# Scratch output of the ScalarE sum-of-squares step in the memory phase's query normalisation

A Trainium2 kernel in raw Bass, reviewed for correctness before it was run.

## The reference

~~~python
import numpy as np
import jax
import jax.numpy as jnp
def _softmax(x, axis=-1):
    return jax.nn.softmax(x, axis=axis)
def _gelu(x):
    return jax.nn.gelu(x, approximate=True)
def _silu(x):
    return jax.nn.silu(x)
def _sigmoid(x):
    return jax.nn.sigmoid(x)
def _layernorm(x, axis=-1, eps=1e-05):
    m = jnp.mean(x, axis=axis, keepdims=True)
    v = jnp.var(x, axis=axis, keepdims=True)
    return (x - m) / jnp.sqrt(v + eps)
def _scatter_add(tgt, idx, src, axis=0):
    return tgt.at[idx].add(src)
def _segment_sum(src, seg, n):
    return jax.ops.segment_sum(src, seg, n)
kernel_name = 'mk_early_fusion_d1_tok_img512_r4_1567cb'
def setup_inputs(seed: int=0):
    np.random.seed(seed)
    _w = jnp.asarray
    def _rec_inputs():
        import jax
        import jax.numpy as jnp
        _rk = jax.random.key(seed)
        x = 7.57192e-06 + 1.00007 * jax.random.normal(jax.random.fold_in(_rk, 1), (64, 3, 224, 224), jnp.float32)
        txt = -1.28643e-11 + 0.999988 * jax.random.normal(jax.random.fold_in(_rk, 2), (64, 32, 128), jnp.float32)
        return (x, txt)
    x, txt = _rec_inputs()
    def _L0_tok_setup():
        import jax, jax.numpy as jnp
        import numpy as np
        DEPTH = 4
        HEADS = 8
        DIM = 128
        HID = 256
        P = 16
        IMG = 224
        GRID = IMG // P
        NPATCH = GRID * GRID
        NTOK = NPATCH + 1
        BATCH = 64
        EPS = 1e-05
        def layernorm(x, w, b):
            mu = jnp.mean(x, axis=-1, keepdims=True)
            var = jnp.mean(jnp.square(x - mu), axis=-1, keepdims=True)
            return (x - mu) * jax.lax.rsqrt(var + EPS) * w + b
        key = jax.random.key(seed)
        ks = jax.random.split(key, 12)
        s = 0.02
        inp = {'x': jax.random.normal(ks[0], (BATCH, 3, IMG, IMG), jnp.float32), 'conv_w': jax.random.normal(ks[1], (3 * P * P, DIM), jnp.float32) * s, 'conv_b': jnp.zeros((DIM,), jnp.float32), 'cls_token': jax.random.normal(ks[2], (1, 1, DIM), jnp.float32) * s, 'pos_embed': jax.random.normal(ks[3], (1, NTOK, DIM), jnp.float32) * s, 'ln1_w': jnp.ones((DEPTH, DIM), jnp.float32), 'ln1_b': jnp.zeros((DEPTH, DIM), jnp.float32), 'qkv_w': jax.random.normal(ks[4], (DEPTH, DIM, 3 * DIM), jnp.float32) * s, 'qkv_b': jnp.zeros((DEPTH, 3 * DIM), jnp.float32), 'proj_w': jax.random.normal(ks[5], (DEPTH, DIM, DIM), jnp.float32) * s, 'proj_b': jnp.zeros((DEPTH, DIM), jnp.float32), 'ln2_w': jnp.ones((DEPTH, DIM), jnp.float32), 'ln2_b': jnp.zeros((DEPTH, DIM), jnp.float32), 'fc1_w': jax.random.normal(ks[6], (DEPTH, DIM, HID), jnp.float32) * s, 'fc1_b': jnp.zeros((DEPTH, HID), jnp.float32), 'fc2_w': jax.random.normal(ks[7], (DEPTH, HID, DIM), jnp.float32) * s, 'fc2_b': jnp.zeros((DEPTH, DIM), jnp.float32), 'norm_w': jnp.ones((DIM,), jnp.float32), 'norm_b': jnp.zeros((DIM,), jnp.float32)}
        return inp
    _L0_tok_all = _L0_tok_setup()
    _L0_tok_in = {k: v for k, v in _L0_tok_all.items() if k in ('conv_w', 'conv_b', 'cls_token', 'pos_embed', 'ln1_w', 'ln1_b', 'qkv_w', 'qkv_b', 'proj_w', 'proj_b', 'ln2_w', 'ln2_b', 'fc1_w', 'fc1_b', 'fc2_w', 'fc2_b', 'norm_w', 'norm_b')}
    del _L0_tok_all
    def _L0_attn_setup():
        import jax, jax.numpy as jnp
        import numpy as np
        from jax import lax
        B, L, D = (8, 512, 128)
        def _mlp(x, w1, w2):
            return x + jax.nn.gelu(x @ w1, approximate=False) @ w2
        def _l2norm(t):
            n = jnp.linalg.norm(t, axis=-1, keepdims=True)
            return t / jnp.maximum(n, 1e-12)
        def _forward(x, conv_w, conv_b, q_w, mem_w1, mem_w2, eta_w1, eta_w2, alpha_w1, alpha_w2):
            xc = lax.conv_general_dilated(jnp.transpose(x, (0, 2, 1)), conv_w, window_strides=(1,), padding=[(3, 0)], feature_group_count=D, dimension_numbers=('NCH', 'OIH', 'NCH')) + conv_b[None, :, None]
            xc = jnp.transpose(xc, (0, 2, 1))
            q = _l2norm(xc @ q_w.T)
            eta_mean = jax.nn.sigmoid(_mlp(xc, eta_w1, eta_w2)).mean(axis=(0, 2))
            alpha_mean = jax.nn.sigmoid(_mlp(xc, alpha_w1, alpha_w2)).mean(axis=(0, 2))
            def step(carry, inp):
                w1, w2 = carry
                q_t, a_t, e_t = inp
                o_t = _mlp(q_t, w1, w2)
                new_w1 = w1 * a_t - e_t * 0.01
                new_w2 = w2 * a_t - e_t * 0.01
                return ((new_w1, new_w2), o_t)
            qs = jnp.transpose(q, (1, 0, 2))
            (_, _), outs = lax.scan(step, (mem_w1, mem_w2), (qs, alpha_mean, eta_mean))
            return jnp.transpose(outs, (1, 0, 2))
        key = jax.random.key(seed)
        ks = jax.random.split(key, 12)
        s = 0.02
        return {'x': jax.random.normal(ks[0], (B, L, D), jnp.float32), 'conv_w': jax.random.normal(ks[1], (D, 1, 4), jnp.float32) * s, 'conv_b': jax.random.normal(ks[2], (D,), jnp.float32) * s, 'q_w': jax.random.normal(ks[3], (D, D), jnp.float32) * s, 'mem_w1': jax.random.normal(ks[4], (D, D), jnp.float32) * s, 'mem_w2': jax.random.normal(ks[5], (D, D), jnp.float32) * s, 'eta_w1': jax.random.normal(ks[6], (D, D), jnp.float32) * s, 'eta_w2': jax.random.normal(ks[7], (D, D), jnp.float32) * s, 'alpha_w1': jax.random.normal(ks[8], (D, D), jnp.float32) * s, 'alpha_w2': jax.random.normal(ks[9], (D, D), jnp.float32) * s}
    _L0_attn_all = _L0_attn_setup()
    _L0_attn_in = {k: v for k, v in _L0_attn_all.items() if k in ('conv_w', 'conv_b', 'q_w', 'mem_w1', 'mem_w2', 'eta_w1', 'eta_w2', 'alpha_w1', 'alpha_w2')}
    del _L0_attn_all
    def _L0_ffn_setup():
        import jax, jax.numpy as jnp
        import numpy as np
        D, H, E, B, S = (128, 512, 16, 8, 2048)
        MAX_GROUP_SIZE = 1024
        MIN_CAPACITY = 8
        CAPACITY_FACTOR = 1.0
        def _group_dims(num_tokens, num_experts):
            num_groups = -(-num_tokens // MAX_GROUP_SIZE)
            while num_tokens % num_groups != 0 or num_groups % num_experts != 0:
                num_groups += 1
            return (num_tokens // num_groups, num_groups)
        key = jax.random.key(seed)
        ks = jax.random.split(key, 6)
        s = 0.02
        return {'x': jax.random.normal(ks[0], (B, S, D), jnp.float32), 'gate_w': jax.random.normal(ks[1], (D, E), jnp.float32) * s, 'w1': jax.random.normal(ks[2], (E, D, H), jnp.float32) * s, 'b1': jnp.zeros((E, H), jnp.float32), 'w2': jax.random.normal(ks[3], (E, H, D), jnp.float32) * s, 'b2': jnp.zeros((E, D), jnp.float32), 'sw1': jax.random.normal(ks[4], (D, H), jnp.float32) * s, 'sb1': jnp.zeros((H,), jnp.float32), 'sw2': jax.random.normal(ks[5], (H, D), jnp.float32) * s, 'sb2': jnp.zeros((D,), jnp.float32)}
    _L0_ffn_all = _L0_ffn_setup()
    _L0_ffn_in = {k: v for k, v in _L0_ffn_all.items() if k in ('gate_w', 'w1', 'b1', 'w2', 'b2', 'sw1', 'sb1', 'sw2', 'sb2')}
    del _L0_ffn_all
    return {'x': x, 'txt': txt, 'L0_tok_conv_w': _L0_tok_in['conv_w'], 'L0_tok_conv_b': _L0_tok_in['conv_b'], 'L0_tok_cls_token': _L0_tok_in['cls_token'], 'L0_tok_pos_embed': _L0_tok_in['pos_embed'], 'L0_tok_ln1_w': _L0_tok_in['ln1_w'], 'L0_tok_ln1_b': _L0_tok_in['ln1_b'], 'L0_tok_qkv_w': _L0_tok_in['qkv_w'], 'L0_tok_qkv_b': _L0_tok_in['qkv_b'], 'L0_tok_proj_w': _L0_tok_in['proj_w'], 'L0_tok_proj_b': _L0_tok_in['proj_b'], 'L0_tok_ln2_w': _L0_tok_in['ln2_w'], 'L0_tok_ln2_b': _L0_tok_in['ln2_b'], 'L0_tok_fc1_w': _L0_tok_in['fc1_w'], 'L0_tok_fc1_b': _L0_tok_in['fc1_b'], 'L0_tok_fc2_w': _L0_tok_in['fc2_w'], 'L0_tok_fc2_b': _L0_tok_in['fc2_b'], 'L0_tok_norm_w': _L0_tok_in['norm_w'], 'L0_tok_norm_b': _L0_tok_in['norm_b'], 'L0_attn_conv_w': _L0_attn_in['conv_w'], 'L0_attn_conv_b': _L0_attn_in['conv_b'], 'L0_attn_q_w': _L0_attn_in['q_w'], 'L0_attn_mem_w1': _L0_attn_in['mem_w1'], 'L0_attn_mem_w2': _L0_attn_in['mem_w2'], 'L0_attn_eta_w1': _L0_attn_in['eta_w1'], 'L0_attn_eta_w2': _L0_attn_in['eta_w2'], 'L0_attn_alpha_w1': _L0_attn_in['alpha_w1'], 'L0_attn_alpha_w2': _L0_attn_in['alpha_w2'], 'L0_ffn_gate_w': _L0_ffn_in['gate_w'], 'L0_ffn_w1': _L0_ffn_in['w1'], 'L0_ffn_b1': _L0_ffn_in['b1'], 'L0_ffn_w2': _L0_ffn_in['w2'], 'L0_ffn_b2': _L0_ffn_in['b2'], 'L0_ffn_sw1': _L0_ffn_in['sw1'], 'L0_ffn_sb1': _L0_ffn_in['sb1'], 'L0_ffn_sw2': _L0_ffn_in['sw2'], 'L0_ffn_sb2': _L0_ffn_in['sb2']}
def reference(x, txt, L0_tok_conv_w, L0_tok_conv_b, L0_tok_cls_token, L0_tok_pos_embed, L0_tok_ln1_w, L0_tok_ln1_b, L0_tok_qkv_w, L0_tok_qkv_b, L0_tok_proj_w, L0_tok_proj_b, L0_tok_ln2_w, L0_tok_ln2_b, L0_tok_fc1_w, L0_tok_fc1_b, L0_tok_fc2_w, L0_tok_fc2_b, L0_tok_norm_w, L0_tok_norm_b, L0_attn_conv_w, L0_attn_conv_b, L0_attn_q_w, L0_attn_mem_w1, L0_attn_mem_w2, L0_attn_eta_w1, L0_attn_eta_w2, L0_attn_alpha_w1, L0_attn_alpha_w2, L0_ffn_gate_w, L0_ffn_w1, L0_ffn_b1, L0_ffn_w2, L0_ffn_b2, L0_ffn_sw1, L0_ffn_sb1, L0_ffn_sw2, L0_ffn_sb2):
    import jax
    import jax.numpy as jnp
    def _L0_tok_ref(x, conv_w, conv_b, cls_token, pos_embed, ln1_w, ln1_b, qkv_w, qkv_b, proj_w, proj_b, ln2_w, ln2_b, fc1_w, fc1_b, fc2_w, fc2_b, norm_w, norm_b):
        import jax, jax.numpy as jnp
        import numpy as np
        DEPTH = 4
        HEADS = 8
        DIM = 128
        HID = 256
        P = 16
        IMG = 224
        GRID = IMG // P
        NPATCH = GRID * GRID
        NTOK = NPATCH + 1
        BATCH = 64
        EPS = 1e-05
        def layernorm(x, w, b):
            mu = jnp.mean(x, axis=-1, keepdims=True)
            var = jnp.mean(jnp.square(x - mu), axis=-1, keepdims=True)
            return (x - mu) * jax.lax.rsqrt(var + EPS) * w + b
        B = x.shape[0]
        hd = DIM // HEADS
        scale = hd ** (-0.5)
        patches = x.reshape(B, 3, GRID, P, GRID, P)
        patches = patches.transpose(0, 2, 4, 1, 3, 5).reshape(B, NPATCH, 3 * P * P)
        tok = patches @ conv_w + conv_b
        cls = jnp.broadcast_to(cls_token, (B, 1, DIM))
        h = jnp.concatenate([cls, tok], axis=1) + pos_embed
        for i in range(DEPTH):
            y = layernorm(h, ln1_w[i], ln1_b[i])
            qkv = (y @ qkv_w[i] + qkv_b[i]).reshape(B, NTOK, 3, HEADS, hd)
            qkv = qkv.transpose(2, 0, 3, 1, 4)
            q, k, v = (qkv[0], qkv[1], qkv[2])
            attn = jax.nn.softmax(jnp.einsum('bhnd,bhmd->bhnm', q, k) * scale, axis=-1)
            o = jnp.einsum('bhnm,bhmd->bhnd', attn, v)
            o = o.transpose(0, 2, 1, 3).reshape(B, NTOK, DIM)
            h = h + (o @ proj_w[i] + proj_b[i])
            y = layernorm(h, ln2_w[i], ln2_b[i])
            y = jax.nn.gelu(y @ fc1_w[i] + fc1_b[i], approximate=False)
            h = h + (y @ fc2_w[i] + fc2_b[i])
        return layernorm(h, norm_w, norm_b)
    def _L0_attn_ref(x, conv_w, conv_b, q_w, mem_w1, mem_w2, eta_w1, eta_w2, alpha_w1, alpha_w2):
        import jax, jax.numpy as jnp
        import numpy as np
        from jax import lax
        B, L, D = (8, 512, 128)
        def _mlp(x, w1, w2):
            return x + jax.nn.gelu(x @ w1, approximate=False) @ w2
        def _l2norm(t):
            n = jnp.linalg.norm(t, axis=-1, keepdims=True)
            return t / jnp.maximum(n, 1e-12)
        def _forward(x, conv_w, conv_b, q_w, mem_w1, mem_w2, eta_w1, eta_w2, alpha_w1, alpha_w2):
            xc = lax.conv_general_dilated(jnp.transpose(x, (0, 2, 1)), conv_w, window_strides=(1,), padding=[(3, 0)], feature_group_count=D, dimension_numbers=('NCH', 'OIH', 'NCH')) + conv_b[None, :, None]
            xc = jnp.transpose(xc, (0, 2, 1))
            q = _l2norm(xc @ q_w.T)
            eta_mean = jax.nn.sigmoid(_mlp(xc, eta_w1, eta_w2)).mean(axis=(0, 2))
            alpha_mean = jax.nn.sigmoid(_mlp(xc, alpha_w1, alpha_w2)).mean(axis=(0, 2))
            def step(carry, inp):
                w1, w2 = carry
                q_t, a_t, e_t = inp
                o_t = _mlp(q_t, w1, w2)
                new_w1 = w1 * a_t - e_t * 0.01
                new_w2 = w2 * a_t - e_t * 0.01
                return ((new_w1, new_w2), o_t)
            qs = jnp.transpose(q, (1, 0, 2))
            (_, _), outs = lax.scan(step, (mem_w1, mem_w2), (qs, alpha_mean, eta_mean))
            return jnp.transpose(outs, (1, 0, 2))
        return _forward(x, conv_w, conv_b, q_w, mem_w1, mem_w2, eta_w1, eta_w2, alpha_w1, alpha_w2)
    def _L0_ffn_ref(x, gate_w, w1, b1, w2, b2, sw1, sb1, sw2, sb2):
        import jax, jax.numpy as jnp
        import numpy as np
        D, H, E, B, S = (128, 512, 16, 8, 2048)
        MAX_GROUP_SIZE = 1024
        MIN_CAPACITY = 8
        CAPACITY_FACTOR = 1.0
        def _group_dims(num_tokens, num_experts):
            num_groups = -(-num_tokens // MAX_GROUP_SIZE)
            while num_tokens % num_groups != 0 or num_groups % num_experts != 0:
                num_groups += 1
            return (num_tokens // num_groups, num_groups)
        Bn, Sn, Dn = x.shape
        En = gate_w.shape[1]
        T = Bn * Sn
        group_size, num_groups = _group_dims(T, En)
        cap = max(int(round(CAPACITY_FACTOR * group_size * num_groups / En)), MIN_CAPACITY)
        xg = x.reshape(num_groups, group_size, Dn)
        logits = jnp.einsum('gsd,de->gse', xg, gate_w)
        probs = jax.nn.softmax(logits, axis=-1)
        flat_probs = probs.transpose(2, 0, 1).reshape(En, T)
        scores, tok_idx = jax.lax.top_k(flat_probs, cap)
        xf = x.reshape(T, Dn)
        toks = xf[tok_idx]
        h = jax.nn.gelu(jnp.einsum('ecd,edh->ech', toks, w1) + b1[:, None, :])
        y = jnp.einsum('ech,ehd->ecd', h, w2) + b2[:, None, :]
        y = y * scores[..., None]
        routed = jnp.zeros_like(xf).at[tok_idx.reshape(-1)].add(y.reshape(-1, Dn))
        shared = jax.nn.gelu(xf @ sw1 + sb1) @ sw2 + sb2
        out = (routed + shared).reshape(Bn, Sn, Dn)
        return out
    h = _L0_tok_ref(x, L0_tok_conv_w, L0_tok_conv_b, L0_tok_cls_token, L0_tok_pos_embed, L0_tok_ln1_w, L0_tok_ln1_b, L0_tok_qkv_w, L0_tok_qkv_b, L0_tok_proj_w, L0_tok_proj_b, L0_tok_ln2_w, L0_tok_ln2_b, L0_tok_fc1_w, L0_tok_fc1_b, L0_tok_fc2_w, L0_tok_fc2_b, L0_tok_norm_w, L0_tok_norm_b)
    h = jnp.concatenate([h, txt], axis=1)
    h = h + _L0_attn_ref(_layernorm(h, axis=-1), L0_attn_conv_w, L0_attn_conv_b, L0_attn_q_w, L0_attn_mem_w1, L0_attn_mem_w2, L0_attn_eta_w1, L0_attn_eta_w2, L0_attn_alpha_w1, L0_attn_alpha_w2)
    h = h + _L0_ffn_ref(_layernorm(h, axis=-1), L0_ffn_gate_w, L0_ffn_w1, L0_ffn_b1, L0_ffn_w2, L0_ffn_b2, L0_ffn_sw1, L0_ffn_sb1, L0_ffn_sw2, L0_ffn_sb2)
    return h
_drawn_inputs = setup_inputs
def setup_inputs(seed=0):
    import zlib
    import numpy as np
    out = dict(_drawn_inputs(seed))
    spreads = {'L0_tok_conv_b': (0.0, 0.1),
     'L0_tok_ln1_w': (1.0, 0.6),
     'L0_tok_ln1_b': (0.0, 0.524),
     'L0_tok_qkv_b': (0.0, 0.1),
     'L0_tok_proj_b': (0.0, 0.1),
     'L0_tok_ln2_w': (1.0, 0.6),
     'L0_tok_ln2_b': (0.0, 0.724),
     'L0_tok_fc1_b': (0.0, 0.1),
     'L0_tok_fc2_b': (0.0, 0.1),
     'L0_tok_norm_w': (1.0, 0.2),
     'L0_tok_norm_b': (0.0, 0.1),
     'L0_ffn_b1': (0.0, 0.8),
     'L0_ffn_b2': (0.0, 0.8),
     'L0_ffn_sb1': (0.0, 0.367),
     'L0_ffn_sb2': (0.0, 0.1)}
    factors = {'L0_tok_cls_token': 24.262,
     'L0_attn_mem_w1': 35.831,
     'L0_attn_mem_w2': 39.837,
     'L0_attn_eta_w1': 200.0,
     'L0_attn_eta_w2': 200.0,
     'L0_attn_alpha_w1': 200.0,
     'L0_attn_alpha_w2': 200.0,
     'L0_ffn_gate_w': 5.728,
     'L0_ffn_w1': 8.0,
     'L0_ffn_w2': 8.0}
    for name, (base, spread) in spreads.items():
        noise = np.random.default_rng([zlib.crc32(name.encode()), seed]).standard_normal(out[name].shape)
        drawn = base * np.exp(spread * noise) if base else spread * noise
        out[name] = jnp.asarray(drawn.astype(out[name].dtype))
    for name, factor in factors.items():
        out[name] = (out[name] * factor).astype(out[name].dtype)
    return out
~~~

## The kernel before

This version failed with a data race:

~~~text
RaceCondition: Single-core race (core 0)
WRITE(y_junk) without proper synchronization with prior op WRITE(y_junk) which is Activation instruction #2657, but this WRITE is only synchronized with Activation instructions through #2656.
Prior Instruction I-35721 : ACT Activation wait:S[y_q]>=1 out=[dt.float32@y_junk_set:[[128, 115], [1, 128]], dt.float32@y_ss_set:[[4, 115], [1, 1]]] in=[dt.float32@y_Q0_set:[[512, 115], [1, 128]], 0, 1, 0] func=ActivationFunctionType.Square 
Current Instruction I-35722 : ACT Activation out=[dt.float32@y_junk_set:[[128, 115], [1, 128]], dt.float32@y_ss_set+1:[[4, 115], [1, 1]]] in=[dt.float32@y_Q0_set+128:[[512, 115], [1, 128]], 0, 1, 0] func=ActivationFunctionType.Square 
~~~

Parts that the change does not touch are left out, as marked.

~~~python
from contextlib import ExitStack
import concourse.bass as bass
from concourse import mybir
F32 = mybir.dt.float32
BF16 = mybir.dt.bfloat16
I32 = mybir.dt.int32
U32 = mybir.dt.uint32
ALU = mybir.AluOpType
ACT = mybir.ActivationFunctionType
AX = mybir.AxisListType
B, D, HEADS, HD = 64, 128, 8, 16
DEPTH, HID = 4, 256
NTOK = 197
TC = 99
TB = 2 * TC
PAIRS = B // 2
PW = 2 * TB
KC = 3 * 16 * 16 // 128
TXT = 32
L = NTOK + TXT
T = B * L
EPS = 1e-5
SPLIT = 6 * HD
# ... lines 24 to 52 left out
class Sems:
    def __init__(self, nc, ctx, names):
        self.nc, self.all = nc, {}
        for n in names.split():
            self.all[n] = ctx.enter_context(nc.semaphore(n))
# ... lines 58 to 79 left out
def patch_phase(nc, g, A):
    NB = 4
    with ExitStack() as ctx:
        s = Sems(nc, ctx, "p_const p_add " + " ".join(f"p_x{u} p_mm{u} p_h{u}" for u in range(NB)))
        xb = ctx.enter_context(nc.sbuf_tensor("xpatch", [128, NB, KC, TB], F32))
        wc = ctx.enter_context(nc.sbuf_tensor("conv_w", [128, KC, D], F32))
        posb = ctx.enter_context(nc.sbuf_tensor("pos", [TC, 2, D], F32))
        rowb = ctx.enter_context(nc.sbuf_tensor("rowb", [TC, 2, D], F32))
        ps = [ctx.enter_context(nc.psum_tensor(f"p_ps{i}", [128, 512], F32)) for i in range(NB)]
# ... lines 89 to 129 left out
LEAD = 6
PROLOGUE = (9, 13, 17, 21, 25, 29)
def layers_phase(nc, g, A):
    with ExitStack() as ctx:
# ... lines 134 to 138 left out
        def sb(name, shape, dt=F32):
            return ctx.enter_context(nc.sbuf_tensor("a_" + name, shape, dt))
# ... lines 141 to 164 left out
        S = ctx.enter_context(nc.psum_tensor("a_S", [128, 2, 512], F32))
        St = ctx.enter_context(nc.psum_tensor("a_St", [128, 2, 512], F32))
        O, M0, M1, M2 = (ctx.enter_context(nc.psum_tensor(n, [128, 512], F32)) for n in ("a_O", "a_M0", "a_M1", "a_M2"))
        stack_rd, max_rd = [s["stack_rd0"], s["stack_rd1"]], [s["max_rd0"], s["max_rd1"]]
        part_wr, w_load = [s["part_wr0"], s["part_wr1"]], [s["w_load0"], s["w_load1"]]
        spill = [[nc.dram_tensor(f"spill_{n}{p}", [HEADS, 3 * HD, PW], BF16).ap() for p in range(2)] for n in "qk"]
# ... lines 171 to 717 left out
def vit(nc, g, A, ctx):
    g.ident = ctx.enter_context(nc.sbuf_tensor("ident", [128, 128], F32))
    g.neg_half = ctx.enter_context(nc.sbuf_tensor("neg_half", [128, 1], F32))
    g.eps = ctx.enter_context(nc.sbuf_tensor("eps", [128, 1], F32))
    g.h = ctx.enter_context(nc.sbuf_tensor("h", [128, 2 * B, D], F32))
    g.all_mean = ctx.enter_context(nc.sbuf_tensor("all_mean", [128, 128], F32))
# ... lines 724 to 726 left out
def lay_out(np, x, p):
    f = {k: np.asarray(v) for k, v in p.items()}
    xp = np.asarray(x).reshape(B, 3, 14, 16, 14, 16).transpose(0, 1, 3, 5, 2, 4).reshape(B, KC, 128, 196)
    X = np.zeros((B, 128, KC, TB), np.float32)
# ... lines 731 to 749 left out
TL = 115
WL = 2 * L
def fuse_phase(nc, g, A):
    with ExitStack() as ctx:
        s = Sems(nc, ctx, "f_load f_set f_diag f_txt0 f_txt1 f_stats f_aggr f_ve f_rstd f_xn f_xw f_y f_out0 f_out1 "
                 "f_stats2 f_aggr2 f_ve2 f_rstd2 f_z f_turned f_zT f_conv f_xc f_up f_gelu f_down f_tanh f_sum")
        def sb(name, shape, dt=F32):
            return ctx.enter_context(nc.sbuf_tensor("f_" + name, shape, dt))
# ... lines 758 to 766 left out
        Tp, Cp = (ctx.enter_context(nc.psum_tensor(n, [128, 512], F32)) for n in ("f_T", "f_C"))
        Up = [ctx.enter_context(nc.psum_tensor(f"f_U{n}", [128, 512], F32)) for n in range(2)]
        Zp = [ctx.enter_context(nc.psum_tensor(f"f_Z{n}", [128, 512], F32)) for n in range(2)]
# ... lines 770 to 846 left out
                    if live(1):
                        wait_alone(act, s["f_conv"], i + 2)
                        nc.scalar.activation(g.xT[:, bass.ds((i + 1) * WL, WL)], Cp[:, 0:WL], ACT.Identity,
                                             bias=taps[:, 4:5]).then_inc(s["f_xc"], 1)
                    if live(0):
                        for n in range(2):
                            wait(act, s["f_down"], 2 * i + n + 1)
                            wait(act, s["f_sum"], 2 * i)
                            nc.scalar.activation(tan[n][:], Zp[n][:, 0:WL], ACT.Tanh, scale=0.5)\
                                .then_inc(s["f_tanh"], 1)
                    if live(2):
                        wait(act, s["f_turned"], i + 3)
                        wait(act, s["f_conv"], i + 1)
                        nc.scalar.activation(zT[p][:, :, 3:3 + NTOK],
                                             Tp[:, 0:2 * NTOK].rearrange("p (b l) -> p b l", b=2), ACT.Copy)
                        nc.scalar.activation(zT[p][:, :, 3 + NTOK:],
                                             Tp[:, 2 * NTOK:WL].rearrange("p (b l) -> p b l", b=2),
                                             ACT.Copy).then_inc(s["f_zT"], 1)
                run_pairs(act, body, 3)
            @block.gpsimd
            def _(pool):
                pool.wait_ge(s["f_load"], 64)
                pool.wait_ge(s["f_set"], 8)
                def sums(i):
                    wait(pool, s["f_sum"], 2 * i)
                    for n in range(2):
                        wait(pool, s["f_tanh"], 2 * i + n + 1)
                        nc.gpsimd.tensor_tensor(g.gate_sum[:, n, :], g.gate_sum[:, n, :], tan[n][:],
                                                ALU.add).then_inc(s["f_sum"], 1)
                def body(i, p, live):
                    q = 1 - p
                    if live(2):
                        wait(pool, s["f_aggr2"], i + 3)
                        nc.gpsimd.tensor_tensor(ve2[:], mv2[:, :, 1], g.eps[0:TC, 0:1].to_broadcast([TC, 5]),
                                                ALU.add).then_inc(s["f_ve2"], 1)
                        wait(pool, s["f_ve2"], i + 3)
                        wait(pool, s["f_z"], i + 2)
                        nc.gpsimd.tensor_tensor(rstd2[:], ve2[:], g.neg_half[0:TC, 0:1].to_broadcast([TC, 5]),
                                                ALU.pow).then_inc(s["f_rstd2"], 1)
                    if live(3):
                        wait(pool, s["f_aggr"], i + 4)
                        nc.gpsimd.tensor_tensor(ve[:], mv[:, :, 1], g.eps[0:TC, 0:1].to_broadcast([TC, 4]),
                                                ALU.add).then_inc(s["f_ve"], 1)
                        wait(pool, s["f_ve"], i + 4)
                        wait(pool, s["f_xn"], i + 3)
                        nc.gpsimd.tensor_tensor(rstd[:], ve[:], g.neg_half[0:TC, 0:1].to_broadcast([TC, 4]),
                                                ALU.pow).then_inc(s["f_rstd"], 1)
                    if live(-1):
                        sums(i - 1)
                    if live(3):
                        wait(pool, s["f_xw"], i + 4)
                        nc.gpsimd.tensor_tensor(y[q][:, 0:4, :], y[q][:, 0:4, :],
                                                norm[:, 1, :].unsqueeze(1).to_broadcast([TC, 4, D]),
                                                ALU.add).then_inc(s["f_y"], 1)
                run_pairs(pool, body, 3)
                sums(PAIRS - 1)
            @block.vector
            def _(dve):
                nc.vector.memset(g.gate_sum[:], 0.0).then_inc(s["f_set"], 1)
                nc.vector.memset(mv2[:], 1.0).then_inc(s["f_set"], 1)
                for p in range(2):
                    nc.vector.memset(y[p][:, 4, :], 0.0).then_inc(s["f_set"], 1)
                    nc.vector.memset(z[p][:], 0.0).then_inc(s["f_set"], 1)
                    nc.vector.memset(zT[p][:, :, 0:3], 0.0).then_inc(s["f_set"], 1)
                dve.wait_ge(s["f_load"], 64)
                for k in range(4):
                    nc.vector.tensor_scalar(diag[:, k, :], g.ident[:], taps[:, k:k + 1], None,
                                            ALU.mult).then_inc(s["f_diag"], 1)
                dve.wait_ge(s["f_set"], 8)
                rows = [TC, TC - 1, TC, TC - 1, 2 * TXT]
                def body(i, p, live):
                    q = 1 - p
                    if live(2):
                        wait(dve, s["f_y"], i + 3)
                        wait(dve, txt_in[p], (i + 2 - p) * 8 + 16)
                        for t, n in enumerate(rows):
                            bn = nc.vector.bn_stats(stats2[0:n, t, :], y[p][0:n, t, :])
                        bn.then_inc(s["f_stats2"], 1)
                        wait_alone(dve, s["f_stats2"], i + 3)
                        wait(dve, s["f_ve2"], i + 2)
                        for t, n in enumerate(rows):
                            bn = nc.vector.bn_aggr(mv2[0:n, t, :], stats2[0:n, t, :])
                        bn.then_inc(s["f_aggr2"], 1)
                    if live(3):
                        for t in range(4):
                            bn = nc.vector.bn_stats(stats[:, t, :], g.h[0:TC, bass.ds((i + 3) * 4 + t, 1), :]
                                                    .rearrange("p o d -> p (o d)"))
                        bn.then_inc(s["f_stats"], 1)
                        wait_alone(dve, s["f_stats"], i + 4)
                        wait(dve, s["f_ve"], i + 3)
                        for t in range(4):
                            bn = nc.vector.bn_aggr(mv[:, t, :], stats[:, t, :])
                        bn.then_inc(s["f_aggr"], 1)
                    if live(2):
                        wait(dve, s["f_aggr2"], i + 3)
                        wait(dve, s["f_rstd2"], i + 3)
                        wait(dve, s["f_turned"], i + 1)
                        for t, n in enumerate(rows):
                            x = nc.vector.tensor_scalar(z[p][0:n, t, :], y[p][0:n, t, :], mv2[0:n, t, 0:1],
                                                        rstd2[0:n, t:t + 1], ALU.subtract, ALU.mult)
                        x.then_inc(s["f_z"], 1)
                    if live(3):
                        wait(dve, s["f_aggr"], i + 4)
                        wait(dve, s["f_rstd"], i + 4)
                        wait(dve, sent[q], 32 * (i + 1 - q) + 64)
                        for t in range(4):
                            x = nc.vector.tensor_scalar(y[q][:, t, :], g.h[0:TC, bass.ds((i + 3) * 4 + t, 1), :]
                                                        .rearrange("p o d -> p (o d)"), mv[:, t, 0:1],
                                                        rstd[:, t:t + 1], ALU.subtract, ALU.mult)
                        x.then_inc(s["f_xn"], 1)
                        wait(dve, s["f_xn"], i + 4)
                        nc.vector.tensor_tensor(y[q][:, 0:4, :], y[q][:, 0:4, :],
                                                norm[:, 0, :].unsqueeze(1).to_broadcast([TC, 4, D]),
                                                ALU.mult).then_inc(s["f_xw"], 1)
                run_pairs(dve, body, 3)
        s.clear()
def memory_phase(nc, g, A):
    LAST = 6
    with ExitStack() as ctx:
        s = Sems(nc, ctx, "y_w1 y_w2 y_wq y_router y_ones y_set y_lg_set y_total y_mean y_step y_scan y_pair y_cols_ps y_cols "
                 + " ".join(f"y_hc{p}" for p in range(4)) + " y_out0 y_out1 "
                 "y_q y_sq y_max y_rinv y_qn y_qT y_q2 y_up y_gelu y_down y_b y_o y_pre y_h2 y_stats y_aggr y_ve y_rstd "
                 "y_shift y_zn y_turned y_zT y_logit y_lg")
        def sb(name, shape, dt=F32):
            return ctx.enter_context(nc.sbuf_tensor("y_" + name, shape, dt))
        w_q, w1, w2 = sb("wq", [D, D]), sb("w1", [D, D]), sb("w2", [D, D + 1])
        router, minus, ones = sb("router", [D, E]), sb("minus", [D, D]), sb("ones", [D, D])
        decay, drift = sb("decay", [D, 2, L]), sb("drift", [D, 2, L])
        mean, zero, one_step = sb("mean", [D, 2, L]), sb("zero", [D, L]), sb("one_step", [D, L])
        decay_col, drift_col = sb("decay_col", [TL, 2]), sb("drift_col", [TL, 2])
        junk, ss, ssm, rinv = sb("junk", [TL, D]), sb("ss", [TL, 4]), sb("ssm", [TL, 4]), sb("rinv", [TL, 4, 1])
        qn = [sb(f"qn{p}", [TL, 4, D]) for p in range(4)]
        hc = [sb(f"hc{p}", [TL, 4, D]) for p in range(4)]
        q_decay, q_drift = ([sb(f"{n}{p}", [D, WL]) for p in range(2)] for n in ("q_decay", "q_drift"))
        gel = [sb(f"gel{p}", [D, WL + 1]) for p in range(2)]
        b, o = sb("b", [TL, 4]), [sb(f"o{p}", [TL, 4, D]) for p in range(2)]
        stats, mv, ve = sb("stats", [TL, 4, 6]), [sb(f"mv{p}", [TL, 4, 2]) for p in range(2)], sb("ve", [TL, 4])
        rstd, shift = ([sb(f"{n}{p}", [TL, 4, 1]) for p in range(2)] for n in ("rstd", "shift"))
        zn = [sb(f"zn{p}", [TL, 4, D]) for p in range(2)]
        Qp = [ctx.enter_context(nc.psum_tensor(f"y_Q{p}", [128, 512], F32)) for p in range(2)]
        QTp, Up, ZTp, Lp = (ctx.enter_context(nc.psum_tensor("y_" + n, [128, 512], F32)) for n in ("QT", "U", "ZT", "L"))
        Op = ctx.enter_context(nc.psum_tensor("y_O", [128, 2, 512], F32))
        hc_in, sent = [s[f"y_hc{p}"] for p in range(4)], [s[f"y_out{p}"] for p in range(2)]
        rows = [TL, TL - 1, TL, TL - 1]
        cols = [(t // 2) * L + (t % 2) * TL for t in range(4)]
        def live(n):
            return 0 <= n < PAIRS
        def o_tile(t):
            return Op[0:TL, t // 2, (t % 2) * (D + 1):(t % 2 + 1) * (D + 1)]
        def o_sums():
            return Op[0:TL, :, 0:2 * (D + 1)].rearrange("p m (c d) -> p m c d", c=2)[:, :, :, D]
        with nc.Block() as block:
            @block.sync
            def _(sp):
                sp.dma_start(w_q[:], A["memory_w"][:, 0]).then_inc(s["y_wq"], 16)
                sp.dma_start(w1[:], A["memory_w"][:, 1]).then_inc(s["y_w1"], 16)
                sp.dma_start(w2[:, 0:D], A["memory_w"][:, 2]).then_inc(s["y_w2"], 16)
                sp.dma_start(router[:], A["router_w"]).then_inc(s["y_router"], 16)
                sp.wait_ge(s["y_set"], 9)
                for i in range(-LAST, PAIRS + 1):
                    n = i + 4
                    if live(n):
                        wait(sp, s["y_h2"], n - 3)
                        for t in range(4):
                            row = n * WL + cols[t]
                            sp.dma_start(hc[n % 4][0:rows[t], t, :], g.hcat[row:row + rows[t], :])\
                                .then_inc(hc_in[n % 4], 16)
                    n = i
                    if live(n):
                        wait(sp, s["y_zn"], n + 1)
                        for t in range(4):
                            row = n * WL + cols[t]
                            sp.dma_start(g.table[row:row + rows[t], 0:D], zn[n % 2][0:rows[t], t, :])\
                                .then_inc(sent[n % 2], 16)
                for p in range(2):
                    sp.wait_ge(sent[p], 32 * PAIRS)
            @block.tensor
            def _(pe):
                def down(n):
                    wait(pe, s["y_gelu"], n + 1)
                    wait(pe, s["y_o"], n)
                    for t in range(4):
                        mm = nc.tensor.matmul(o_tile(t), gel[n % 2][:, cols[t]:cols[t] + TL], w2[:], start=True, stop=True)
                    mm.then_inc(s["y_down"], 1)
                def up(n):
                    wait(pe, s["y_q2"], 2 * (n + 1))
                    wait(pe, s["y_gelu"], n)
                    nc.tensor.matmul(Up[:, 0:WL], w1[:], q_decay[n % 2][:], start=True, stop=False)
                    nc.tensor.matmul(Up[:, 0:WL], minus[:], q_drift[n % 2][:], start=False,
                                     stop=True).then_inc(s["y_up"], 1)
                def turn_z(n):
                    wait(pe, s["y_zn"], n + 1)
                    wait(pe, s["y_zT"], n)
                    for t in range(4):
                        mm = nc.tensor.transpose(ZTp[:, cols[t]:cols[t] + rows[t]], zn[n % 2][0:rows[t], t, :],
                                                 g.ident[0:rows[t], 0:rows[t]])
                    mm.then_inc(s["y_turned"], 1)
                def turn_q(n):
                    wait(pe, s["y_qn"], n + 1)
                    wait(pe, s["y_q2"], 2 * n)
                    for t in range(4):
                        mm = nc.tensor.transpose(QTp[:, cols[t]:cols[t] + rows[t]], qn[n % 4][0:rows[t], t, :],
                                                 g.ident[0:rows[t], 0:rows[t]])
                    mm.then_inc(s["y_qT"], 1)
                def logit(n):
                    wait(pe, s["y_zT"], n + 1)
                    wait(pe, s["y_lg"], n)
                    for t in range(4):
                        at = n * WL + cols[t]
                        mm = nc.tensor.matmul(Lp[0:rows[t], t * E:(t + 1) * E], g.xT[:, at:at + rows[t]], router[:],
                                              start=True, stop=True)
                    mm.then_inc(s["y_logit"], 1)
                def query(n):
                    wait(pe, s["y_qn"], n - 1)
                    for t in range(4):
                        at = n * WL + cols[t]
                        mm = nc.tensor.matmul(Qp[n % 2][0:TL, t * D:(t + 1) * D], g.xT[:, at:at + TL], w_q[:],
                                              start=True, stop=True)
                    mm.then_inc(s["y_q"], 1)
                pe.wait_ge(s["y_ones"], 1)
                for k in range(2):
                    for item in range(2):
                        mm = nc.tensor.matmul(Lp[:, k * L:(k + 1) * L], ones[:], g.gate_sum[:, k, item * L:(item + 1) * L],
                                              start=(item == 0), stop=(item == 1))
                    mm.then_inc(s["y_total"], 1)
                pe.wait_ge(s["y_wq"], 16)
                pe.wait_ge(s["y_set"], 9)
                for i in range(-LAST, PAIRS + 3):
                    if i == -3:
                        pe.wait_ge(s["y_scan"], 2)
                        for k, rowwise in enumerate((decay, drift)):
                            for c in range(2):
                                mm = nc.tensor.matmul(ZTp[0:rows[c], 2 * k + c:2 * k + c + 1],
                                                      rowwise[:, 0, c * TL:c * TL + rows[c]], g.all_mean[:, 0:1],
                                                      start=True, stop=True)
                        mm.then_inc(s["y_cols_ps"], 1)
                        pe.wait_ge(s["y_w1"], 16)
                        pe.wait_ge(s["y_w2"], 16)
                        pe.wait_ge(s["y_router"], 16)
                    if i == 0:
                        pe.wait_ge(s["y_cols"], 2)
                        pe.wait_ge(s["y_lg_set"], 1)
                    if live(i + 2):
                        down(i + 2)
                    if live(i + 3):
                        up(i + 3)
                    if live(i - 1):
                        turn_z(i - 1)
                    if live(i + 4):
                        turn_q(i + 4)
                    if live(i - 2):
                        logit(i - 2)
                    if live(i + 6):
                        query(i + 6)
            @block.scalar
            def _(act):
                def normalise(n):
                    wait(act, s["y_shift"], n + 1)
                    wait(act, s["y_turned"], n - 1)
                    wait(act, sent[n % 2], 64 * (n // 2))
                    for t in range(4):
                        a = nc.scalar.activation(zn[n % 2][:, t, :], g.h[0:TL, 4 * n + t, :], ACT.Identity,
                                                 bias=shift[n % 2][:, t, :], scale=rstd[n % 2][:, t, :])
                    a.then_inc(s["y_zn"], 1)
                def weigh(n):
                    wait(act, s["y_b"], n + 1)
                    wait(act, s["y_h2"], n - 1)
                    for t in range(4):
                        a = nc.scalar.activation(o[n % 2][:, t, :], o_tile(t)[:, 0:D], ACT.Identity,
                                                 bias=b[:, t:t + 1], scale=decay_col[:, t % 2:t % 2 + 1])
                    a.then_inc(s["y_o"], 1)
                def gelu(n):
                    wait(act, s["y_up"], n + 1)
                    wait(act, s["y_down"], n - 1)
                    nc.scalar.activation(gel[n % 2][:, 0:WL], Up[:, 0:WL], ACT.Gelu).then_inc(s["y_gelu"], 1)
                def squares(n):
                    wait(act, s["y_q"], n + 1)
                    wait(act, s["y_max"], n)
                    for t in range(4):
                        a = nc.scalar.activation(junk[:], Qp[n % 2][0:TL, t * D:(t + 1) * D], ACT.Square,
                                                 accum_out=ss[:, t:t + 1])
                    a.then_inc(s["y_sq"], 1)
                act.wait_ge(s["y_set"], 9)
                for i in range(-LAST, PAIRS + 1):
                    if live(i):
                        normalise(i)
                    if live(i + 2):
                        weigh(i + 2)
                    if live(i + 3):
                        gelu(i + 3)
                    if live(i + 6):
                        squares(i + 6)
            @block.gpsimd
            def _(pool):
                def add_q(n):
                    wait(pool, hc_in[n % 4], 64 * (n // 4 + 1))
                    wait(pool, s["y_qn"], n + 1)
                    nc.gpsimd.tensor_tensor(hc[n % 4][:], hc[n % 4][:], qn[n % 4][:], ALU.add).then_inc(s["y_pre"], 1)
                def first_rinv(n):
                    wait(pool, s["y_sq"], n + 1)
                    nc.gpsimd.tensor_scalar(ssm[:], ss[:], 1e-24, None, ALU.max).then_inc(s["y_max"], 1)
                    wait(pool, s["y_max"], n + 1)
                    wait(pool, s["y_qn"], n)
                    nc.gpsimd.tensor_tensor(rinv[:, :, 0], ssm[:], g.neg_half[0:TL, 0:1].to_broadcast([TL, 4]),
                                            ALU.pow).then_inc(s["y_rinv"], 1)
                def second_rstd(n):
                    wait(pool, s["y_aggr"], n + 1)
                    wait(pool, s["y_rstd"], n)
                    nc.gpsimd.tensor_tensor(ve[:], mv[n % 2][:, :, 1], g.eps[0:TL, 0:1].to_broadcast([TL, 4]),
                                            ALU.add).then_inc(s["y_ve"], 1)
                    wait(pool, s["y_ve"], n + 1)
                    wait(pool, s["y_zn"], n - 1)
                    nc.gpsimd.tensor_tensor(rstd[n % 2][:, :, 0], ve[:], g.neg_half[0:TL, 0:1].to_broadcast([TL, 4]),
                                            ALU.pow).then_inc(s["y_rstd"], 1)
                nc.gpsimd.memset(g.xT[:, T:T + 1], 0.0).then_inc(s["y_set"], 1)
                for p in range(4):
                    nc.gpsimd.memset(hc[p][:], 0.0).then_inc(s["y_set"], 1)
                for p in range(2):
                    nc.gpsimd.memset(gel[p][:, WL:WL + 1], 0.0).then_inc(s["y_set"], 1)
                nc.gpsimd.memset(minus[:], -1.0).then_inc(s["y_set"], 1)
                nc.gpsimd.memset(w2[:, D:D + 1], -1.0).then_inc(s["y_set"], 1)
                pool.wait_ge(s["y_set"], 9)
                for i in range(-LAST, PAIRS):
                    if live(i + 1):
                        second_rstd(i + 1)
                    if live(i + 2):
                        add_q(i + 2)
                    if live(i + 6):
                        first_rinv(i + 6)
            @block.vector
            def _(dve):
                def negate(n):
                    wait(dve, s["y_rstd"], n + 1)
                    wait(dve, s["y_zn"], n - 1)
                    nc.vector.scalar_tensor_tensor(shift[n % 2][:, :, 0], mv[n % 2][:, :, 0], -1.0, rstd[n % 2][:, :, 0],
                                                   ALU.mult, ALU.mult).then_inc(s["y_shift"], 1)
                def unit(n):
                    wait(dve, s["y_rinv"], n + 1)
                    wait(dve, s["y_qT"], n - 3)
                    wait(dve, s["y_pre"], n - 3)
                    nc.vector.tensor_tensor(qn[n % 4][:], Qp[n % 2][0:TL, :].rearrange("p (t d) -> p t d", t=4),
                                            rinv[:].to_broadcast([TL, 4, D]), ALU.mult).then_inc(s["y_qn"], 1)
                def residual(n):
                    wait(dve, s["y_o"], n + 1)
                    wait(dve, s["y_pre"], n + 1)
                    nc.vector.tensor_tensor(g.h[0:TL, 4 * n:4 * n + 4, :], o[n % 2][:], hc[n % 4][:],
                                            ALU.add).then_inc(s["y_h2"], 1)
                def second_stats(n):
                    wait(dve, s["y_h2"], n + 1)
                    wait(dve, s["y_aggr"], n)
                    for t in range(4):
                        bn = nc.vector.bn_stats(stats[:, t, :], g.h[0:TL, 4 * n + t, :])
                    bn.then_inc(s["y_stats"], 1)
                def second_aggr(n):
                    wait(dve, s["y_stats"], n + 1)
                    wait(dve, s["y_shift"], n - 1)
                    for t in range(4):
                        bn = nc.vector.bn_aggr(mv[n % 2][:, t, :], stats[:, t, :])
                    bn.then_inc(s["y_aggr"], 1)
                def scaled(n, k):
                    wait(dve, s["y_qT"], n + 1)
                    wait(dve, s["y_up"], n - 1)
                    dst, by = ((q_decay, decay), (q_drift, drift))[k]
                    nc.vector.tensor_tensor(dst[n % 2][:], QTp[:, 0:WL], by[:].rearrange("p b l -> p (b l)"),
                                            ALU.mult).then_inc(s["y_q2"], 1)
                def row_sum(n):
                    wait(dve, s["y_down"], n + 1)
                    wait(dve, s["y_o"], n)
                    nc.vector.tensor_tensor(b[:].rearrange("p (m c) -> p m c", m=2), o_sums(),
                                            drift_col[:].unsqueeze(1).to_broadcast([TL, 2, 2]),
                                            ALU.mult).then_inc(s["y_b"], 1)
                def keep(n):
                    wait(dve, s["y_turned"], n + 1)
                    nc.vector.tensor_copy(g.xT[:, n * WL:(n + 1) * WL], ZTp[:, 0:WL]).then_inc(s["y_zT"], 1)
                def logits(n):
                    wait(dve, s["y_logit"], n + 1)
                    nc.vector.tensor_copy(g.logits[:, :, 2 * n:2 * n + 2, :],
                                          Lp[0:TL, 0:4 * E].rearrange("p (b c e) -> p c b e", b=2, c=2)).then_inc(s["y_lg"], 1)
                nc.vector.memset(ones[:], 1.0).then_inc(s["y_ones"], 1)
                nc.vector.memset(zero[:], 0.0).then_inc(s["y_step"], 1)
                nc.vector.memset(decay[:, :, 0:1], 1.0).then_inc(s["y_step"], 1)
                nc.vector.memset(drift[:, :, 0:1], 0.0).then_inc(s["y_step"], 1)
                nc.vector.memset(decay_col[:], 1.0).then_inc(s["y_step"], 1)
                nc.vector.memset(drift_col[:], 0.0).then_inc(s["y_step"], 1)
                dve.wait_ge(s["y_total"], 2)
                for k in range(2):
                    nc.vector.tensor_scalar(mean[:, k, :], Lp[:, k * L:(k + 1) * L], 0.5 / (B * D), 0.5, ALU.mult,
                                            ALU.add).then_inc(s["y_mean"], 1)
                dve.wait_ge(s["y_mean"], 2)
                nc.vector.memset(Lp[0:TL, 0:4 * E], 0.0).then_inc(s["y_lg_set"], 1)
                nc.vector.tensor_scalar(one_step[:], mean[:, 0, :], 0.01, None, ALU.mult).then_inc(s["y_step"], 1)
                dve.wait_ge(s["y_step"], 6)
                nc.vector.tensor_tensor_scan(decay[:, 0, 1:L], mean[:, 1, 0:L - 1], zero[:, 0:L - 1], 1.0,
                                             ALU.mult, ALU.add).then_inc(s["y_scan"], 1)
                nc.vector.tensor_tensor_scan(drift[:, 0, 1:L], mean[:, 1, 0:L - 1], one_step[:, 0:L - 1], 0.0,
                                             ALU.mult, ALU.add).then_inc(s["y_scan"], 1)
                dve.wait_ge(s["y_scan"], 2)
                for k in (decay, drift):
                    nc.vector.tensor_copy(k[:, 1, 1:L], k[:, 0, 1:L]).then_inc(s["y_pair"], 1)
                dve.wait_ge(s["y_pair"], 2)
                for i in range(-LAST, PAIRS + 3):
                    if i == -3:
                        dve.wait_ge(s["y_cols_ps"], 1)
                        for k, col in enumerate((decay_col, drift_col)):
                            for c in range(2):
                                op = nc.vector.tensor_copy(col[0:rows[c], c:c + 1], ZTp[0:rows[c], 2 * k + c:2 * k + c + 1])
                            op.then_inc(s["y_cols"], 1)
                        dve.wait_ge(s["y_cols"], 2)
                    if live(i):
                        negate(i)
# ... lines 1257 to 1275 left out
E = 16
CAP = T // E
EH = 512
BLK = L
ROW = D + E
RUN = BLK + 4
ROWS = [TL, TL - 1, TL, TL - 1]
COLS = [(t // 2) * L + (t % 2) * TL for t in range(4)]
BITS = 30
GROUPS = [[0], [1], [2, 3], [4, 5, 6, 7], [8, 9, 10, 11, 12, 13, 14, 15]]
XROWS, XCOLS = [120, 112, 112, 114], [0, 120, 232, 344]
XL = 120
SLOTS = WL + XCOLS[3] + XL
FIRST_BIT = 1
LAST_BIT = FIRST_BIT + BITS // 2 - 1
FIRST_EXPERT = LAST_BIT + 4
AHEAD = 12
def tail_phase(nc, g, A, out):
    UNITS = 2 * E
    with ExitStack() as ctx:
# ... lines 1296 to 1301 left out
        W = T // 8
        def sb(name, shape, dt=F32):
            return ctx.enter_context(nc.sbuf_tensor("z_" + name, shape, dt))
# ... lines 1305 to 1324 left out
        hot = [gt[0:B, p * SLOTS // 2:(p + 1) * SLOTS // 2].bitcast(BF16) for p in range(2)]
        local, inside, junk = sb("local", [XL, 2]), sb("inside", [XL, 2]), sb("junk", [XL, 2, BLK])
        old = g.h[:].rearrange("p t d -> p (t d)")
        def reuse(pair, pairs, parts=128):
# ... lines 1329 to 1337 left out
        U = [ctx.enter_context(nc.psum_tensor(f"z_U{n}", [128, 512], F32)) for n in range(4)]
        O = [ctx.enter_context(nc.psum_tensor(f"z_O{p}", [128, 512], F32)) for p in range(2)]
        X, C = (ctx.enter_context(nc.psum_tensor(n, [128, 512], F32)) for n in ("z_X", "z_C"))
# ... lines 1341 to 1352 left out
        with nc.Block() as block:
# ... lines 1354 to 1577 left out
            def _(dve):
# ... lines 1579 to 1667 left out
                def tokens(e, r):
# ... lines 1669 to 1678 left out
                    for t in range(2):
                        nc.vector.tensor_scalar(junk[:, t, :], two[0:XL, t, 0:BLK], local[:, t:t + 1], None,
                                                ALU.is_le, ALU.add, accum_out=inside[:, t:t + 1]).then_inc(s["inside"], 1)
                    dve.wait_ge(s["inside"], 2 * (n_r + 1))
# ... lines 1683 to 1766 left out
def build(nc, A, out):
    with ExitStack() as ctx:
        g = Core()
        vit(nc, g, A, ctx)
        g.xT = ctx.enter_context(nc.sbuf_tensor("xT", [D, T + 1], F32))
        g.logits = ctx.enter_context(nc.sbuf_tensor("logits", [TL, 2, B, E], F32))
        g.token = ctx.enter_context(nc.sbuf_tensor("token", [XL, E, 8], I32))
        g.hcat = nc.dram_tensor("hcat", [T, D], F32).ap()
        g.table = nc.dram_tensor("table", [T, ROW], F32).ap()
        g.counts = nc.dram_tensor("counts", [E, B, RUN], BF16).ap()
        with ExitStack() as mctx:
            g.gate_sum = mctx.enter_context(nc.sbuf_tensor("gate_sum", [D, 2, WL], F32))
# ... lines 1779 to 1781 left out
def kernel(x, txt, **params):
# ... lines 1783 to 1790 left out
    A = {k: nc.dram_tensor(f"in_{k}", v.shape, mybir.dt.from_np(v.dtype), kind="ExternalInput").ap()
         for k, v in arrays.items()}
    out = nc.dram_tensor("out", [T, D], F32, kind="ExternalOutput").ap()
# ... lines 1794 to 1797 left out
~~~

## The change

The query rows of each pair are normalised to unit length, and ScalarE forms the four row sums of squares per pair with `ACT.Square` and `accum_out`. Only the sums are wanted, so the squared elements go to a scratch tensor. The change widens that scratch from `[TL, D]` to `[TL, 4, D]` and gives each of the four activations its own slice. The four can then run back to back with no wait between them, which removes the reported write-after-write.

~~~diff
--- before.py
+++ after.py
@@ -973,9 +973,9 @@
         router, minus, ones = sb("router", [D, E]), sb("minus", [D, D]), sb("ones", [D, D])
         decay, drift = sb("decay", [D, 2, L]), sb("drift", [D, 2, L])
         mean, zero, one_step = sb("mean", [D, 2, L]), sb("zero", [D, L]), sb("one_step", [D, L])
         decay_col, drift_col = sb("decay_col", [TL, 2]), sb("drift_col", [TL, 2])
-        junk, ss, ssm, rinv = sb("junk", [TL, D]), sb("ss", [TL, 4]), sb("ssm", [TL, 4]), sb("rinv", [TL, 4, 1])
+        junk, ss, ssm, rinv = sb("junk", [TL, 4, D]), sb("ss", [TL, 4]), sb("ssm", [TL, 4]), sb("rinv", [TL, 4, 1])
         qn = [sb(f"qn{p}", [TL, 4, D]) for p in range(4)]
         hc = [sb(f"hc{p}", [TL, 4, D]) for p in range(4)]
         q_decay, q_drift = ([sb(f"{n}{p}", [D, WL]) for p in range(2)] for n in ("q_decay", "q_drift"))
         gel = [sb(f"gel{p}", [D, WL + 1]) for p in range(2)]
@@ -1122,9 +1122,9 @@
                 def squares(n):
                     wait(act, s["y_q"], n + 1)
                     wait(act, s["y_max"], n)
                     for t in range(4):
-                        a = nc.scalar.activation(junk[:], Qp[n % 2][0:TL, t * D:(t + 1) * D], ACT.Square,
+                        a = nc.scalar.activation(junk[:, t, :], Qp[n % 2][0:TL, t * D:(t + 1) * D], ACT.Square,
                                                  accum_out=ss[:, t:t + 1])
                     a.then_inc(s["y_sq"], 1)
                 act.wait_ge(s["y_set"], 9)
                 for i in range(-LAST, PAIRS + 1):
~~~

## The check

The check is the build for the chip, then a run in the instruction-level simulator with its race detector on. The run must end, and the outputs must be finite and agree with the reference within bounds. The ways it can end:

A. it passes
B. a data race: two accesses to the same memory (SBUF, PSUM or DRAM) that nothing orders, a PSUM bank conflict among them
C. a semaphore race: a wait that different increments can meet, or an increment or clear that is not ordered with a wait and can change what the wait sees
D. deadlock or hang: instructions wait on each other for ever, whether the build finds the cycle, the simulator stops, or the run times out
E. NaN or inf turns up in an output or on the way
F. wrong values: finite, but they differ from the reference by more than the check allows
G. a read of memory that was never written or still holds another tile's data, or an access out of bounds
H. the build refuses the kernel: no space, an operand or instruction that the hardware rules do not allow, or a check of the builder such as low-precision accumulation
I. the chip stops the program with an error

## The review, before the run

**`junk` (the reported race).** The four activations of one `squares(n)` now write disjoint slices `junk[:, t, :]` and disjoint columns `ss[:, t:t + 1]`. Across trips, `squares(n)` waits `y_max >= n`. Pool raises that in `first_rinv(n-1)` after waiting `y_sq >= n`, which sits on the last activation of `squares(n-1)`. Both the rewrite of `junk` and the reuse of `ss` are closed.

**Space.** `junk` grows from 512 to 2048 bytes per partition. The globals take about 137.6 KB (`h` 65,536, `xT` 58,628, `logits` 8,192, `gate_sum` 3,664, small rest). This phase takes about 48 KB, so the sum is about 185 KB, below the roughly 208 KiB usable. PSUM is eight banks, unchanged.

**What the earlier run never reached.** It stopped at the second activation of `squares(0)`, so the rest of the pipeline is unproven with this step on ScalarE.
- `Qp[n%2]`: `query` waits `y_qn >= n-1`, so `unit(n-2)` is done; `unit` follows `squares` through `y_rinv`. Safe.
- `rinv`: the pow waits `y_qn >= n`. Safe.
- `qn` ring of four: `unit` waits `y_qT` and `y_pre >= n-3`. Safe.
- `hc`: loads wait `y_h2 >= n-3`; four DMAs give 64, matching `64 * (n // 4 + 1)`. Safe.
- `zn`: `y_turned >= n-1` and `sent >= 64 * (n // 2)`; final total 1024 = `32 * PAIRS`. Safe.
- `Up`, `gel`, `Op`, `b`, `o`, `QTp`, `ZTp`, `Lp`: each reuse waits for the last reader. Safe.
- `y_set` is 1+4+2+1+1 = 9; `y_step` is 6; `y_cols` is 2. Counts match.
- Row 114 of tiles 1 and 3 in `hc` accumulates, but stays finite and is never stored.

**`ssm`, the weak place.** Pool writes it with `tensor_scalar(ssm[:], ss[:], 1e-24, None, ALU.max)` and reads it in the following pow. Before the next max, the only wait is `wait(pool, s["y_sq"], n + 1)`.

Take n = 1. `y_sq >= 2` comes from `squares(1)`, which waited `y_q >= 2` and `y_max >= 1`. `y_max` fires before the pow, and `query(1)` waits on no `y_qn`. Nothing Pool has waited on shows that pow(0) has finished reading `ssm` when max(1) overwrites it.

For n = 2 to 4, `query(n)` reaches only `unit(n-2)`, hence pow(n-2), one short. From n = 5 on, `second_rstd(n-5)` lies between and waits on its own `y_ve`, which covers the earlier pow. So the gap is in the first trips only.

The two instructions are on the same in-order engine, and each core works on its own partitions, so the values should be right on silicon. The detector, however, has just rejected two ScalarE writes that program order alone separated.

The rest of this phase waits for exactly this kind of reuse: `wait(pool, s["y_rstd"], n)` before `ve` and `wait(dve, s["y_aggr"], n)` before `stats` protect only same-engine readers. `ssm` has no matching `wait(pool, s["y_rinv"], n)`. Whether a same-engine write after read is reported is the open question.

**Deadlock.** From the visible loops, each wait at trip i points to work of trip i or earlier. The order inside the VectorE loop is not shown, so some doubt stays.

**Numerics.** `max(ss, 1e-24)^-0.5` matches the reference norm clamp. The decay/drift algebra and the -1 column of `w2` agree with the scan. The change does not alter any value that is used.

Least trust: `ssm` between pow(n-1) and max(n) for n = 1 to 4.

A 0.38, B 0.48, C 0.02, D 0.03, E 0.01, F 0.05, G 0.01, H 0.01, I 0.01.

Forecast: B.

## The result

The version failed with a data race.

~~~text
RaceCondition: Single-core race (core 0)
WRITE(y_ssm) without proper synchronization with prior op READ(y_ssm) which is Pool instruction #2164, but this WRITE is only synchronized with Pool instructions through #2163.
Prior Instruction I-36430 :  PL TensorTensor wait:S[y_max]>=1 out=[dt.float32@y_rinv_set:[[4, 115], [1, 4]]] in=[dt.float32@y_ssm_set:[[4, 115], [1, 4]], dt.float32@neg_half_set:[[1, 115], [0, 4]]] op=AluOpType.pow  update:S[y_rinv]++1
Current Instruction I-36432 :  PL TensorScalarPtr wait:S[y_sq]>=2 out=[dt.float32@y_ssm_set:[[4, 115], [1, 4]]] in=[dt.float32@y_ss_set:[[4, 115], [1, 4]], 0.000000000000000000000001] op0=AluOpType.max reverse0=False op1=AluOpType.bypass reverse1=False apply_transpose=False is_tensor_scalar_addr=False is_scalar_tensor_tensor=False is_tensor_tensor_scan=False negate_second_output=False  update:S[y_max]++1
~~~

## The repair

A later version passed the same check. Against the failing version:

~~~diff
--- before.py
+++ after.py
@@ -1138,18 +1138,19 @@
                         squares(i + 6)
             @block.gpsimd
             def _(pool):
                 def add_q(n):
                     wait(pool, hc_in[n % 4], 64 * (n // 4 + 1))
                     wait(pool, s["y_qn"], n + 1)
                     nc.gpsimd.tensor_tensor(hc[n % 4][:], hc[n % 4][:], qn[n % 4][:], ALU.add).then_inc(s["y_pre"], 1)
                 def first_rinv(n):
                     wait(pool, s["y_sq"], n + 1)
+                    wait(pool, s["y_rinv"], n)
                     nc.gpsimd.tensor_scalar(ssm[:], ss[:], 1e-24, None, ALU.max).then_inc(s["y_max"], 1)
                     wait(pool, s["y_max"], n + 1)
                     wait(pool, s["y_qn"], n)
                     nc.gpsimd.tensor_tensor(rinv[:, :, 0], ssm[:], g.neg_half[0:TL, 0:1].to_broadcast([TL, 4]),
                                             ALU.pow).then_inc(s["y_rinv"], 1)
                 def second_rstd(n):
                     wait(pool, s["y_aggr"], n + 1)
                     wait(pool, s["y_rstd"], n)
                     nc.gpsimd.tensor_tensor(ve[:], mv[n % 2][:, :, 1], g.eps[0:TL, 0:1].to_broadcast([TL, 4]),
~~~

## Why

The fault is in `first_rinv`, which the change does not touch. Pool writes `ssm` with `nc.gpsimd.tensor_scalar(ssm[:], ss[:], 1e-24, None, ALU.max)` and reads it in the `ALU.pow` that follows. `ssm` is a single buffer. Within `first_rinv`, the only wait before the max is `wait(pool, s["y_sq"], n + 1)`.

The two waits printed in the message give the trips. The pow has `wait:S[y_max]>=1`, so n + 1 = 1 and it is the pow of `first_rinv(0)`, at i = -6. The max has `wait:S[y_sq]>=2`, so it belongs to `first_rinv(1)`, at i = -5. In those trips `second_rstd` and `add_q` are not live, so Pool runs max(0), pow(0), max(1), pow(1) in a row.

What does max(1) know to be finished?

- `y_sq` reaches 2 at the end of `squares(1)`.
- `squares(1)` waited for `y_q` at 2 and `y_max` at 1. Max(0) raises `y_max` to 1.
- `y_q` reaches 2 at the end of `query(1)`, which waits for `y_qn >= 0`. That demands nothing, so no path runs through `unit(0)` and `y_rinv`.
- TensorE has issued only `query(0)` before it in this loop, and ScalarE only `squares(0)`.

The chain therefore ends at max(0), one instruction before pow(0). This fits "only synchronized with Pool instructions through #2163", with the pow as #2164. The detector does not accept program order on one engine as order between the pow's read and the max's write.

The version before already held this hole. Its run stopped earlier, at the second activation into `junk`. The new slices `junk[:, t, :]` removed that stop: `y_sq` at 2 means `squares(0)` and `squares(1)` both completed without a report.

The repair adds one line, `wait(pool, s["y_rinv"], n)`, before the max. Pow raises `y_rinv` once per trip, so only the completion of pow(n-1) brings it to n. The max now waits for the very instruction that reads the old `ssm`, on every trip after the first. The pow stands earlier in the same instruction stream, so the wait adds no new way to block for ever. It is a real ordering and not a silenced report, and the repaired version passed the whole check. The diff shows no other line, so the widened `junk`, the rings, the counts and the numerics needed no change.

The neighbouring `second_rstd` already had the matching form: `wait(pool, s["y_rstd"], n)` before `ve` is rewritten.

The evidence does not settle on how many trips the hole was open. The printed code shows it for n = 1 and n = 2. From n = 3, `up(n - 3)` on TensorE also waits for `y_q2`. Where its producers stand in VectorE's loop is in lines left out, so cover by that route for n = 3 and 4 is possible.

## On a chip

Harm is unlikely, but no chip run is shown. The Trainium skill's "GPSIMD Engine Reference" says each core works on its own 16 partitions and begins the next instruction once its share of the previous one is done; its stated hazard is a core that reads partitions another core wrote. Here both instructions touch the same partitions of `ssm`, so each core should have read its old values before it overwrites them.

## The review in hindsight

The review was right in letter, buffer and trip. The deciding step was to follow `y_sq >= 2` backwards: "`y_max` fires before the pow, and `query(1)` waits on no `y_qn`." The message confirms exactly that pair. The comparison with `wait(pool, s["y_rstd"], n)` even named the line that the repair adds.

It left 0.38 for a pass because it held open whether a same-engine write after read is reported. The earlier message, about two ScalarE writes in program order, already pointed to a strict detector, and the review used it so.

One flaw: "For n = 2 to 4, `query(n)` reaches only `unit(n-2)`" looks at `query` alone. At n = 3 and 4, `up(n - 3)` runs before it on TensorE and waits for `y_q2`. VectorE's order is left out there, so the claim was not closed for those two trips. The forecast did not depend on it.

## What to carry to other kernels

When a fix removes the race that stopped a run, look for the same kind of gap in the instructions that run had not yet reached. For each single scratch buffer, find its last reader and check that the next writer stands behind a wait (its own, or indirect cover through other waits) or an explicit drain that shows this reader finished, even when both are on one engine. A semaphore raised by the buffer's writer, here `y_max`, does not show that the reader behind it has finished. Trace the first trips of a software pipeline separately, because the waits of later stages that might give indirect cover are not yet live.
